# A change to a kernel

A Trainium2 kernel in raw Bass. Each change is traced through the code before it is run; then its result is given, and at the end why.

## The inputs

From the reference program:

~~~python
kernel_name = 'mk_hybrid_d2_jaxref_r4_5d9b63'
~~~

The reference program's inputs, by name, type and shape:

~~~text
L0_attn_a_x: float32 [8, 512, 256]
L0_attn_a_W_q: float32 [256, 256]
L0_attn_a_W_k: float32 [256, 256]
L0_attn_a_W_v: float32 [256, 256]
L0_attn_a_W_o: float32 [256, 256]
L0_attn_a_W_down_kv: float32 [256, 64]
L0_attn_a_W_up_k: float32 [64, 256]
L0_attn_a_W_up_v: float32 [64, 256]
L0_attn_b_Wqkv: float32 [256, 768]
L0_attn_b_Wo: float32 [256, 256]
L0_ffn_Wg: float32 [256, 256]
L0_ffn_bg: float32 [256]
L0_ffn_We: float32 [8, 256, 256]
L0_ffn_be: float32 [8, 256]
L1_attn_a_qkv_w: float32 [768, 256]
L1_attn_a_out_w: float32 [256, 256]
L1_attn_a_out_b: float32 [256]
L1_attn_b_w_dk: float32 [256, 128]
L1_attn_b_b_dk: float32 [128]
L1_attn_b_w_dv: float32 [256, 128]
L1_attn_b_b_dv: float32 [128]
L1_attn_b_w_uk: float32 [128, 256]
L1_attn_b_b_uk: float32 [256]
L1_attn_b_w_uv: float32 [128, 256]
L1_attn_b_b_uv: float32 [256]
L1_attn_b_w_o: float32 [256, 256]
L1_attn_b_b_o: float32 [256]
L1_ffn_Wr: float32 [256, 8]
L1_ffn_W1: float32 [8, 256, 1024]
L1_ffn_W2: float32 [8, 1024, 256]
~~~

## The kernel

This version passes the check below. Parts that the changes do not touch are left out, as marked.

~~~python
from contextlib import ExitStack
import numpy as np
import concourse.bass as bass
from concourse import mybir
F32, BF16 = mybir.dt.float32, mybir.dt.bfloat16
I32, U32 = mybir.dt.int32, mybir.dt.uint32
ALU, ACT, AX = mybir.AluOpType, mybir.ActivationFunctionType, mybir.AxisListType
P = 128
NB, S, D = 8, 512, 256
H, HD = 16, 16
E = 8
F = 1024
# ... lines 13 to 15 left out
def apart(eng, value, held):
    if isinstance(value, int):
        return value
    value = eng.to_reg(value)
    eng.wait_ge(held, 16)
    return value
# ... lines 22 to 33 left out
    slot, back, weight = (g[n][:, t0:t0 + nt] for n in ("slot", "back", "weight"))
    te, wg, bg, nmr, loaded = g["te"][half], g["wg"], g["bg"], g["nmr"], g["gate_loaded"]
# ... lines 36 to 38 left out
        def sb(name, shape, dt):
            return ctx.enter_context(nc.sbuf_tensor(f"{g['layer']}r{half}_{name}", shape, dt))
        def sem(name):
            return nc.alloc_semaphore(f"{g['layer']}r{half}_{name}")
        psT = ctx.enter_context(nc.psum_tensor(f"{g['layer']}r{half}_turned", [P, 2, S], F32))
        psL = ctx.enter_context(nc.psum_tensor(f"{g['layer']}r{half}_logits", [P, 2, LP, 2, D], F32))
        psR = ctx.enter_context(nc.psum_tensor(f"{g['layer']}r{half}_ranks", [P, nt, E], F32))
        psC = ctx.enter_context(nc.psum_tensor(f"{g['layer']}r{half}_totals", [P, nt, E], F32))
# ... lines 47 to 52 left out
            first = sb("first", [P, nt], U32)
# ... lines 54 to 135 left out
            def normalise(q):
                if capacity:
                    return
                for t in range(4):
                    i = q * 4 + t
                    act.activation(XN[:, i + t0, :], X[:, i + t0, :], ACT.Identity, bias=nmr[:, bass.ds(i + t0, 1)],
                                   scale=RSTD[:, 0, bass.ds(i + t0, 1)]).then_inc(xn_ready, 1)
# ... lines 143 to 182 left out
            def normalise(q):
                if not capacity:
                    return
                for t in range(4):
                    i = t0 + q * 4 + t
                    dve.tensor_scalar(XN[:, i, :], X[:, i, :], MV[:, i, 0:1], RSTD[:, 0, bass.ds(i, 1)],
                                      ALU.subtract, ALU.mult).then_inc(xn_ready, 1)
# ... lines 190 to 295 left out
def experts_small(nc, g, half, alongside):
    te, we, be, xe, ye = g["te"][half], g["we"], g["be"], g["xe"][half], g["ye"][half]
    RING = 8
    with ExitStack() as ctx:
        def sb(name, shape, dt):
            return ctx.enter_context(nc.sbuf_tensor(f"{g['layer']}x{half}_{name}", shape, dt))
        def sem(name):
            return nc.alloc_semaphore(f"{g['layer']}x{half}_{name}")
        psT = ctx.enter_context(nc.psum_tensor(f"{g['layer']}x{half}_turned", [P, 2, S], F32))
        psY = ctx.enter_context(nc.psum_tensor(f"{g['layer']}x{half}_results", [P, 2, S], F32))
# ... lines 306 to 312 left out
        def tile_experts(engine, b):
            _, at = nc.values_load_multi_w_load_instructions(te[0:1, bass.ds(b * RING, RING)], engines=[engine], min_val=0,
# ... lines 315 to 339 left out
        def _(pe):
# ... lines 341 to 356 left out
            def ring(b, more):
                at = tile_experts(mybir.EngineType.PE, b)
# ... lines 359 to 384 left out
        def _(dve):
# ... lines 386 to 391 left out
            def ring(b):
                at = tile_experts(mybir.EngineType.DVE, b)
# ... lines 394 to 401 left out
        st = ctx.enter_context(nc.sbuf_tensor(f"{g['layer']}s_st", [P, 4, 6], F32))
        relu_done, added, bns_done = (nc.alloc_semaphore(f"{g['layer']}s_{n}") for n in ("relu_done", "added", "bns_done"))
# ... lines 404 to 427 left out
def experts_large(nc, g, ins, last_layer):
# ... lines 429 to 431 left out
    with ExitStack() as ctx:
        def sb(name, shape, dt):
            return ctx.enter_context(nc.sbuf_tensor(f"{g['layer']}x_{name}", shape, dt))
        def sem(name):
            return nc.alloc_semaphore(f"{g['layer']}x_{name}")
        psT = ctx.enter_context(nc.psum_tensor(f"{g['layer']}x_turned", [P, 2, S], F32))
        psH = ctx.enter_context(nc.psum_tensor(f"{g['layer']}x_inner", [P, 3, S], F32))
        psY = ctx.enter_context(nc.psum_tensor(f"{g['layer']}x_results", [P, 2, S], F32))
# ... lines 440 to 493 left out
        def _(pe):
# ... lines 495 to 526 left out
            def pair(j, more):
# ... lines 528 to 539 left out
        def _(act):
# ... lines 541 to 553 left out
            def pair(j, more):
# ... lines 555 to 564 left out
        def _(dve):
# ... lines 566 to 579 left out
            def pair(j):
# ... lines 581 to 599 left out
def global_tensors(nc, ctx):
    def sb(name, shape, dt):
        return ctx.enter_context(nc.sbuf_tensor(name, shape, dt))
    g = {"X": sb("X", [P, NT, D], F32), "MV": sb("MV", [P, NT, 2], F32), "RSTD": sb("RSTD", [P, 2, NT], F32),
         "ident": sb("ident_sb", [P, P], F32), "identb": sb("identb", [P, P], BF16), "eps": sb("eps", [P, 1], F32),
         "before": sb("before", [P, P], BF16), "ones": sb("ones", [P, P], BF16),
         "con_sb": sb("con_sb", [P, CON_WIDTH], F32),
         "cleared": nc.alloc_semaphore("cleared"),
         "xe": [nc.dram_tensor(f"dispatched{h}", [HALF_SLOTS, D], F32, kind="Internal").ap() for h in range(2)],
         "ye": [nc.dram_tensor(f"results{h}", [HALF_SLOTS, D], F32, kind="Internal").ap() for h in range(2)],
         "cap_xe": nc.dram_tensor("cap_dispatched", [CAP_SLOTS, D], F32, kind="Internal").ap(),
         "cap_ye": nc.dram_tensor("cap_results", [CAP_SLOTS + 1, D], F32, kind="Internal").ap()}
# ... lines 612 to 624 left out
def routed_layer(nc, g, ins, capacity, last_layer=False):
    with ExitStack() as ctx:
        def sb(name, shape, dt):
            return ctx.enter_context(nc.sbuf_tensor(f"{g['layer']}_{name}", shape, dt))
        g = dict(g, XN=sb("XN", [P, NT, D], F32), slot=sb("slot", [P, NT], I32), back=sb("back", [P, NT], I32),
# ... lines 630 to 632 left out
                 gate_loaded=nc.alloc_semaphore(f"{g['layer']}_gate_loaded"))
        scattered = [nc.alloc_semaphore(f"{g['layer']}_scattered{h}") for h in range(2)]
        first, second = range(HALF_TILES), range(HALF_TILES, NT)
# ... lines 636 to 647 left out
        loaded = nc.alloc_semaphore(f"{g['layer']}_weights_loaded")
        gathered_early = nc.alloc_semaphore(f"{g['layer']}_gathered_early")
        gathered = [nc.alloc_semaphore(f"{g['layer']}_gathered{i}") for i in range(8)]
# ... lines 651 to 676 left out
def prepare(nc, g, w, folded):
# ... lines 678 to 682 left out
    with ExitStack() as ctx:
        X, MV = g["X"], g["MV"]
        before = ctx.enter_context(nc.sbuf_tensor("before_f", [P, P], F32))
# ... lines 686 to 689 left out
        kb = ctx.enter_context(nc.sbuf_tensor("fold_kb", [P, 2], F32))
# ... lines 691 to 694 left out
        def sem(name):
            return nc.alloc_semaphore(f"fold_{name}")
        loaded = {n: sem(f"{n}_loaded") for n in ("a", "c", "d")}
# ... lines 698 to 773 left out
        def _(dve):
# ... lines 775 to 782 left out
            dve.tensor_tensor(vb[:, :], psF[:, 0, 2:4], t["buv"][:, :], ALU.add).then_inc(bias_done, 1)
            dve.tensor_tensor(kb[:, :], psF[:, 0, 0:2], t["buk"][:, :], ALU.add).then_inc(bias_done, 1)
            dve.wait_ge(bias_done, 2)
            dve.tensor_copy(vbw[:, :, :], vb[:, :].unsqueeze(2).to_broadcast([P, 2, P])).then_inc(bias_done, 1)
            dve.wait_ge(xb_ready, 1)
            dve.tensor_tensor(xb[:, :], psF[:, 7, 0:D], t["bo"][:, :], ALU.add).then_inc(bias_done, 1)
            dve.wait_ge(con_loaded, 48)
            dve.tensor_copy(g["identb"][:, :], g["ident"][:, :])
            dve.tensor_copy(g["before"][:, :], before[:, :])
def mha_layer(nc, g, ins, decay, scale, project_q, biased, aside=()):
    X, MV, RSTD = g["X"], g["MV"], g["RSTD"]
    ident, identb = g["ident"], g["identb"]
# ... lines 795 to 832 stand in the diff
    PREV = ["OT3", "aT0", "aT1", "Wo0", "Wo1"]
    assert USES == sorted(USES) and {n for _, n in USES} == {*PRO, *PREV, "OT0", "OT1", "OT2", "mT0", "mT1", "mT2", "mT3"}
    MID = [n for _, n in USES]
# ... lines 836 to 842 stand in the diff
        if tag == "first":
            return len(ORDER["pre"])
        if tag == "post":
            return base("last", NB - 1) + len(ORDER["last"])
        return (b - 1) * len(MID) + (len(ORDER["pre"]) + len(ORDER["first"]))
    def use(tag, b, name):
        return base(tag, b) + ORDER[tag].index(name)
# ... lines 850 to 858 left out
    with ExitStack() as ctx:
        def sb(name, shape, dt):
            return ctx.enter_context(nc.sbuf_tensor(f"{g['layer']}_{name}", shape, dt))
        def sem(name):
            return nc.alloc_semaphore(f"{g['layer']}_{name}")
        psA = ctx.enter_context(nc.psum_tensor(f"{g['layer']}_scores_q", [P, 3, S], F32))
        psB = ctx.enter_context(nc.psum_tensor(f"{g['layer']}_scores_k", [P, 2, S], F32))
        psO = ctx.enter_context(nc.psum_tensor(f"{g['layer']}_out_heads", [P, S], F32))
        psM = ctx.enter_context(nc.psum_tensor(f"{g['layer']}_work", [P, 2, S], F32))
        wk, wv, wo = (sb(n, [P, 2, D], F32) for n in ("wk", "wv", "wo"))
# ... lines 869 to 876 stand in the diff
        Vraw, Vaug = sb("Vraw", [P, 4, D], F32), sb("Vaug", [P, 4, H, 32], F32)
        mx, mr = sb("mx", [P, 2, 4, 4], F32), sb("mr", [P, 4, 4], F32)
        mp, mT = sb("mp", [P, 4, 3, 4], BF16), sb("mT", [12, S], BF16)
# ... lines 880 to 883 left out
        if decay:
            tab = sb("tab", [P, 2, S], F32)
# ... lines 886 to 888 left out
        else:
            tab = sb("tab", [P, 2, S], F32)
            sh = sb("sh", [P, 2, S], F32)
# ... lines 892 to 898 stand in the diff
        ones_set = sem("ones_set")
        root, rstd_done = sem("root"), sem("rstd_done")
        xn_ready = sem("xn_ready")
        xbias_done = sem("xbias_done")
        m_ready = sem("work_ready")
# ... lines 904 to 911 stand in the diff
        b_ready, exp_done = sem("b_ready"), sem("exp_done")
        e_ready, e_exp, sel_done = sem("e_ready"), sem("e_exp"), sem("sel_done")
        vaug_done, pv_done, o_taken = sem("vaug_done"), sem("pv_done"), sem("o_taken")
# ... lines 915 to 917 left out
        tiles = {"wq": wq, "wk": wk, "wv": wv, "wo": wo, "tab": tab}
        if decay:
            tiles["corr"] = corr
# ... lines 921 to 972 stand in the diff
                for v in range(NV):
# ... lines 974 to 1017 stand in the diff
        def _(pe):
            def work(tag, b, nb, name):
                m, before = bank(tag, b, name), emptied(tag, b, name) - 1
                if not (isinstance(before, int) and before == 0):
                    pe.wait_ge(m_taken[m], before)
                kind, n = name[:-1], int(name[-1])
                if name in ("k0", "aT0", "Wo0"):
                    first, second = {"k0": ("xT0", "xT1"), "aT0": ("OT3", "OT3"), "Wo0": ("aT0", "aT1")}[name]
                    if bank(tag, b, first) not in (m, bank(tag, b, second)):
                        pe.wait_ge(m_taken[bank(tag, b, first)], emptied(tag, b, first))
                    if bank(tag, b, second) != m:
                        pe.wait_ge(m_taken[bank(tag, b, second)], emptied(tag, b, second))
                if kind == "xT":
                    pe.wait_ge(xn_ready, (nb + 1) * XN)
                    for t in range(4):
                        src = xn[:, t, n * P:(n + 1) * P]
# ... lines 1034 to 1057 left out
                elif kind == "Wo":
                    for t in range(2):
                        for c in range(2):
                            tok = (2 * n + t) * P
                            last = pe.matmul(psM[:, m, t * D:(t + 1) * D], attnT[:, c, tok:tok + P], wo[:, c, :],
                                             start=(c == 0), stop=(c == 1))
                last.then_inc(m_ready, 1)
# ... lines 1065 to 1071 stand in the diff
                hh = 4 * (grp % 2) + h
                pe.matmul(psA[:, A_BANK[k], :], QS[0:96, 0, c, hh, qt * P:(qt + 1) * P],
                          KS[0:96, NV - 1, c, hh, :], start=True, stop=True).then_inc(a_ready, 1)
            def exp_scores(b, s):
                grp, kt, h = s // 16, s // 4 % 4, s % 4
# ... lines 1077 to 1092 left out
                if decay and h == 3:
                    kk = s // 4
# ... lines 1095 to 1100 left out
                    last.then_inc(e_ready, 1)
            def value_sums(b, kk):
                grp, kt = kk // 4, kk % 4
                if kk == 0:
                    pe.wait_ge(vaug_done, b + 1)
                if kt == 0 and not (isinstance(b, int) and b * 4 + grp < 1):
                    pe.wait_ge(o_taken, b * 4 + grp)
                pe.wait_ge(sel_done if decay else exp_done, (b * 16 + (kk + 1)) * (2 if decay else 4))
                if decay and kt:
                    for h in range(4):
                        pe.matmul(psO[32 * h:32 * h + 32, kt * P:(kt + 1) * P], Vaug[:, kt, 4 * grp + h, :],
# ... lines 1112 to 1118 stand in the diff
                                         low[:, kk % 2, h, :], start=False, stop=False)
                last.then_inc(pv_done, 1)
            for name in ORDER["pre"][:-1]:
                if name in ("k0", "q0", "v0"):
                    pe.wait_ge(loaded_by[f"w{name[0]}"], 16)
                work("pre", 0, 0, name)
# ... lines 1125 to 1131 left out
            pe.wait_ge(ones_set, 1 + NV)
            pe.wait_ge(loaded_by["wo"], 16)
            def body(tag, b):
                for s in range(64):
                    grp, o = divmod(s, 16)
                    exp_scores(b, s)
                    if o % 4 == PV_AT:
                        if s > PV_AT:
                            value_sums(b, s // 4 - 1)
                        elif tag != "first":
                            value_sums(b - 1, 15)
                    for ahead, of, a in groups(s, tag, A_AT):
                        max_scores(b + ahead, of, a)
                    for at, name in USES:
                        if at == s and name in ORDER[tag]:
# ... lines 1147 to 1153 stand in the diff
            for name in ORDER["post"]:
                work("post", NB, NB - 1, name)
        @block.scalar
        def _(act):
            act.activation(RSTD[:, 1, :], MV[:, :, 1], ACT.Sqrt, bias=g["eps"][:, :]).then_inc(root, 1)
            act.activation(warm[:, :], g["eps"][:, :], ACT.Exp)
            if biased:
                act.wait_ge(loaded_by["kb"], 16)
            def take(tag, b, nb, name):
                act.wait_ge(m_ready, use(tag, b, name) + 1)
                kind, n, m = name[:-1], int(name[-1]), bank(tag, b, name)
                if kind == "xT":
                    if not project_q and not (isinstance(nb, int) and nb == 0):
# ... lines 1167 to 1180 stand in the diff
                    ins_ = act.copy(Vraw[:, 2 * n:2 * n + 2, :].rearrange("p t d -> p (t d)"), psM[:, m, :])
                elif kind == "mT":
                    grp = nb * 4 + n
                    if not (isinstance(grp, int) and grp == 0):
                        act.wait_ge(rows_loaded, grp * (16 * ROW_DMAS))
                    ins_ = act.copy(mT[:, :], psM[:, m, :].bitcast(BF16)[0:12, 0:S])
                else:
                    ins_ = act.copy(attnT[:, n, :], psM[:, m, :])
                ins_.then_inc(m_taken[m], 1)
# ... lines 1190 to 1196 stand in the diff
                if v == 0 and f"{o}{c}" in PRO:
                    take("pre", 0, 0, f"{o}{c}")
                if i:
                    middle_part(0, i - 1)
            middle_part(0, NCH - 1)
            for name in ("v0", "v1", "mT0"):
                take("pre", 0, 0, name)
            def take_heads(b, grp):
                act.wait_ge(pv_done, b * 16 + (4 * grp + 4))
                n = b * 4 + grp
                act.copy(Osb[:, :], psO[:, :]).then_inc(o_taken, 1)
            def body(tag, b):
                for s in range(64):
# ... lines 1210 to 1218 stand in the diff
                        if not (isinstance(b, int) and b * 16 + kk < 2):
                            act.wait_ge(pv_done, b * 16 + (kk - 1))
                        act.activation(low[:, kk % 2, :, :].rearrange("p h q -> p (h q)"), psA[:, 2, :], ACT.Exp,
                                       scale=scale).then_inc(e_exp, 1)
                    if o == PV_AT + 1:
                        if grp:
                            take_heads(b, grp - 1)
                        elif tag != "first":
                            take_heads(b - 1, 3)
                    for at, name in USES:
                        if at + 1 == s and name in ORDER[tag] and name in BY_ACT:
                            nb = b - 1 if name in PREV else b + 1 if name in PRO + ["mT0"] else b
                            take(tag, b, nb, name)
                    if tag != "last":
                        for j in range(NCH):
# ... lines 1234 to 1240 stand in the diff
            for name in ("aT0", "aT1"):
                take("post", NB, NB - 1, name)
        @block.vector
        def _(dve):
# ... lines 1245 to 1247 left out
            def normalise(nb, t):
                i = nb * 4 + t
                if project_q:
                    dve.tensor_scalar(xn[:, t, :], X[:, i, :], MV[:, i, 0:1], RSTD[:, 0, bass.ds(i, 1)],
                                      ALU.subtract, ALU.mult).then_inc(xn_ready, 1)
                    return
                for c in range(2):
                    half = slice(c * P, (c + 1) * P)
                    dve.tensor_scalar(xn[:, t, half].rearrange("p (a y h) -> p h y a", a=8, y=2),
                                      X[:, i, half].rearrange("p (h y a) -> p h y a", y=2, a=8), MV[:, i, 0:1],
                                      RSTD[:, 0, bass.ds(i, 1)], ALU.subtract, ALU.mult).then_inc(xn_ready, 1)
# ... lines 1259 to 1265 stand in the diff
                cnt = nb * NCH + (j - 1)
                if not (isinstance(cnt, int) and cnt <= 0):
                    dve.wait_ge(r1_done, apart(dve, cnt, loaded))
                if decay:
                    dve.tensor_tensor(fc[:, j % 2, :], src, tab[:, v, :], ALU.mult).then_inc(rot_done, 1)
# ... lines 1271 to 1283 stand in the diff
                if a == 0 and not (isinstance(nb, int) and nb * 4 + grp < 2):
                    dve.wait_ge(ms_done, apart(dve, nb * 16 + 4 * (grp - 1), loaded))
                qt, h = divmod(a, 4)
                if decay:
                    if not (isinstance(nb, int) and nb * 64 + k < 2):
                        dve.wait_ge(a_done, apart(dve, nb * 64 + (k - 1), loaded))
# ... lines 1290 to 1293 left out
            def split_maxima(tag, b, nb, grp):
                n = nb * 4 + grp
                dve.wait_ge(a_done, (n + 1) * NAG)
# ... lines 1297 to 1328 left out
            def add_out(tag, b, nb, name):
                j = int(name[-1])
                n, m = use(tag, b, name), bank(tag, b, name)
                dve.wait_ge(m_ready, n + 1)
# ... lines 1333 to 1336 left out
                dve.tensor_tensor(xs, xs, psM[:, m, :].rearrange("p (t d) -> p t d", t=2), ALU.add).then_inc(m_taken[m], 1)
                dve.wait_ge(m_taken[m], apart(dve, emptied(tag, b, name), loaded))
                for t in range(2):
                    dve.bn_stats(st[:, t, :], X[:, i + t, :]).then_inc(bns_done, 1)
                dve.wait_ge(bns_done, apart(dve, nb * 4 + (2 * j + 2), loaded))
                for t in range(2):
                    dve.bn_aggr(mv[:, t, :], st[:, t, :]).then_inc(agg_done, 1)
                dve.wait_ge(agg_done, nb * 4 + (2 * j + 2))
                dve.tensor_copy(MV[:, bass.ds(i, 2), :], mv[:, :, :])
# ... lines 1346 to 1359 stand in the diff
                maxima(0, 0, a)
            split_maxima("pre", 0, 0, 0)
            for g in (1, 2):
# ... lines 1363 to 1375 stand in the diff
                        maxima(b + ahead, of, a)
                    for ahead, of, a in groups(s, tag, SPLIT_AT):
                        split_maxima(tag, b, b + ahead, of)
                    for at, name in USES:
                        if at + 1 == s and name in ORDER[tag] and name not in BY_ACT:
                            nb = b - 1 if name in PREV else b
                            (normalise_heads if name[:2] == "OT" else add_out)(tag, b, nb, name)
                    if tag != "last":
# ... lines 1384 to 1395 stand in the diff
        def _(pool):
            for v in range(NV):
                nc.gpsimd.memset(KS[96:99, v, :, :, :], 1.0).then_inc(ones_set, 1)
                pool.wait_ge(ones_set, v + 1)
            nc.gpsimd.memset(Vaug[:, :, :, 16:32], 1.0).then_inc(ones_set, 1)
            pool.wait_ge(ones_set, NV + 1)
            pool.wait_ge(loaded_by["xb" if biased else "tab"], 16)
            def add_bias(nb):
                pool.wait_ge(xn_ready, (nb + 1) * XN)
                xs = X[:, bass.ds(nb * 4, 4), :]
                nc.gpsimd.tensor_tensor(xs, xs, xb[:, :].unsqueeze(1).to_broadcast([P, 4, D]), ALU.add).then_inc(
                    xbias_done, 1)
# ... lines 1408 to 1414 stand in the diff
                lo = low[:, kk % 2, :, :]
                nc.gpsimd.affine_select(out=lo, in_=lo, compare_op=ALU.is_ge, fill=0.0, base=-1,
                                        pattern=[[0, 4], [1, P]], channel_multiplier=-1).then_inc(sel_done, 1)
            if biased:
                add_bias(0)
            def body(tag, b):
                for s in range(64):
                    if decay and s % 4 == 3:
                        select(b, s // 4)
                    if tag == "first" and s % 4 == 0 and ASIDE_FROM <= s < ASIDE_FROM + 4 * len(aside):
                        aside[(s - ASIDE_FROM) // 4](pool)
# ... lines 1426 to 1439 stand in the diff
    X, MV, RSTD, ident = g["X"], g["MV"], g["RSTD"], g["ident"]
    scale = 1.0 / D ** 0.5
    WI = 6
    with ExitStack() as ctx:
        def sb(name, shape):
            return ctx.enter_context(nc.sbuf_tensor(f"{g['layer']}_{name}", shape, F32))
        def ps(name, shape):
            return ctx.enter_context(nc.psum_tensor(f"{g['layer']}_{name}", shape, F32))
        def sem(name):
            return nc.alloc_semaphore(f"{g['layer']}_{name}")
# ... lines 1450 to 1458 left out
        loaded, root, rstd_done = sem("loaded"), sem("root"), sem("rstd_done")
# ... lines 1460 to 1525 left out
            def body(b, p, last=False):
                def ahead(i):
                    if not last:
                        work(b + 1, 1 - p, i)
                ahead(0)
                turn(b, 0)
                ahead(1)
                values(b, p, 0)
                scores(b, p, 2)
                turn(b, 1)
                ahead(2)
                values(b, p, 1)
                scores(b, p, 3)
                turn(b, 2)
                ahead(3)
                values(b, p, 2)
                ahead(4)
                turn(b, 3)
                ahead(5)
                if not last:
                    scores(b + 1, 1 - p, 0)
                values(b, p, 3)
                if not last:
                    scores(b + 1, 1 - p, 1)
# ... lines 1550 to 1557 left out
        def _(act):
            act.activation(RSTD[:, 1, :], MV[:, :, 1], ACT.Sqrt, bias=g["eps"][:, :]).then_inc(root, 1)
            def take(b, p, i):
                act.wait_ge(w_ready, b * WI + (i + 1))
                src = psW[:, i % 2, :]
# ... lines 1563 to 1594 left out
            def body(b, p, last=False):
                def ahead(i):
                    if not last:
                        take(b + 1, 1 - p, i)
                ahead(0)
                take_probs(b, 0)
                ahead(1)
                exps(b, 2)
                take_probs(b, 1)
                ahead(2)
                exps(b, 3)
                take_probs(b, 2)
                ahead(3)
                ahead(4)
                take_probs(b, 3)
                ahead(5)
                if not last:
                    exps(b + 1, 0)
                    exps(b + 1, 1)
# ... lines 1614 to 1621 left out
        def _(dve):
# ... lines 1623 to 1626 left out
            def normalise(b, p):
                if not (isinstance(b, int) and b < 2):
                    dve.wait_ge(w_ready, b * WI - 10)
                for t in range(4):
                    i = b * 4 + t
                    dve.tensor_scalar(xn[:, p, t, :], X[:, i, :], MV[:, i, 0:1], RSTD[:, 0, bass.ds(i, 1)],
                                      ALU.subtract, ALU.mult).then_inc(xn_ready, 1)
# ... lines 1634 to 1664 left out
            def body(b, p, more=True, last=False):
                maximum(b, 2)
                add_out(b, 0)
                maximum(b, 3)
                if more:
                    normalise(b + 2, p)
                add_out(b, 1)
                add_out(b, 2)
                if not last:
                    maximum(b + 1, 0)
                    maximum(b + 1, 1)
                add_out(b, 3)
# ... lines 1677 to 1693 left out
def hybrid_stack(nc, w, out):
    with ExitStack() as ctx:
        g = global_tensors(nc, ctx)
        folded = {n: nc.dram_tensor(f"folded_{n}", s, F32, kind="Internal").ap() for n, s in FOLDED.items()}
        experts_a = {"wg": w["gate_a"], "bg": w["gate_bias"], "we": w["we"], "be": w["be"]}
        experts_b = {"wg": w["gate_b"], "w1": w["w1"], "w2": w["w2"], "out": out}
        decay = {"load": [("wk", folded["a_wk"]), ("tab", w["decay_tab"]), ("wq", w["a_wq"]), ("wv", folded["a_wv"]),
# ... lines 1701 to 1730 left out
def tables():
# ... lines 1732 to 1737 left out
    decay = np.broadcast_to(np.stack([np.exp(.01 * (i - S / 2)), np.exp(-.01 * (i - S / 2))]), (P, 2, S))
# ... lines 1739 to 1784 left out
~~~

## The check

Each version is built for the chip and then run in the instruction-level simulator with its race detector on. The run must end, and the outputs must be finite and agree with the reference within bounds. A version can fail by a data race, a semaphore race, a deadlock, NaN or inf, wrong values, a read of memory that it has not written, or a refusal by the build. The simulator fills memory that was never written with NaN and refuses most reads of bytes that still belong to an earlier tile.

## Change 1, to the kernel above

~~~diff
--- before.py
+++ after.py
@@ -795,38 +795,35 @@
     NV = 2 if decay else 1
     NCH = 4 * NV
     NAG = 16
+    SPAN, SPLIT_BEFORE = (-26, -11), -10
     if decay:
-        MAXIMA_SPAN = [(-20, -9), (-22, -13), (-20, -9), (-21, -11)]
-        SPLIT_BEFORE, PV_AT, THIRD_AT = -9, 3, 1
-        USES = [(6, "OT3"), (7, "xT0"), (8, "xT1"), (10, "mT1"), (11, "aT0"), (12, "k0"), (13, "k1"), (15, "aT1"),
-                (16, "q0"), (19, "q1"), (21, "OT0"), (23, "Wo0"), (23, "Wo1"), (24, "v0"), (26, "mT2"), (28, "v1"),
-                (40, "OT1"), (41, "mT3"), (54, "OT2"), (58, "mT0")]
-        ROTATE_AT, FIRST_AT = [12, 13, 16, 17, 20, 21, 24, 25], [13, 14, 17, 18, 20, 21, 25, 26]
-        MIDDLE_AT = [15, 16, 19, 20, 21, 24, 28, 28]
+        PV_AT = 3
+        USES = [(0, "xT0"), (1, "xT1"), (3, "k0"), (5, "q0"), (7, "OT3"), (8, "mT1"), (10, "aT0"), (11, "k1"), (13, "q1"),
+                (14, "aT1"), (17, "Wo0"), (18, "Wo1"), (22, "OT0"), (24, "mT2"), (26, "v0"), (28, "v1"), (38, "OT1"),
+                (40, "mT3"), (54, "OT2"), (56, "mT0")]
+        ROTATE_AT, MIDDLE_AT = [6, 7, 9, 12, 15, 18, 21, 24], [12, 15, 18, 22, 25, 28, 31, 34]
     elif project_q:
-        MAXIMA_SPAN = [(-20, -9), (-24, -9), (-24, -12), (-21, -8)]
-        SPLIT_BEFORE, PV_AT, THIRD_AT = -8, 2, 1
-        USES = [(4, "OT3"), (5, "xT0"), (6, "xT1"), (7, "aT0"), (8, "k0"), (10, "mT1"), (12, "k1"), (13, "aT1"),
-                (14, "q0"), (16, "Wo0"), (17, "q1"), (19, "Wo1"), (20, "OT0"), (25, "v0"), (26, "mT2"), (28, "v1"),
-                (36, "OT1"), (42, "mT3"), (55, "OT2"), (58, "mT0")]
-        ROTATE_AT, FIRST_AT = [10, 13, 17, 24], [15, 19, 25, 27]
-        MIDDLE_AT = [17, 20, 28, 29]
+        PV_AT = 2
+        USES = [(0, "xT0"), (1, "xT1"), (3, "k0"), (5, "q0"), (6, "OT3"), (8, "mT1"), (10, "aT0"), (11, "k1"), (13, "q1"),
+                (14, "aT1"), (17, "Wo0"), (19, "Wo1"), (21, "OT0"), (24, "mT2"), (26, "v0"), (28, "v1"), (37, "OT1"),
+                (40, "mT3"), (53, "OT2"), (56, "mT0")]
+        ROTATE_AT, MIDDLE_AT = [6, 8, 14, 17], [13, 19, 25, 31]
     else:
-        MAXIMA_SPAN = [(-20, -9), (-24, -9), (-24, -11), (-21, -9)]
-        SPLIT_BEFORE, PV_AT, THIRD_AT = -9, 2, 2
-        USES = [(4, "OT3"), (5, "xT0"), (6, "xT1"), (7, "aT0"), (8, "k0"), (10, "mT1"), (11, "k1"), (13, "aT1"),
-                (16, "Wo0"), (19, "Wo1"), (20, "OT0"), (25, "v0"), (26, "mT2"), (28, "v1"), (36, "OT1"), (42, "mT3"),
-                (55, "OT2"), (57, "mT0")]
-        ROTATE_AT, FIRST_AT = [10, 13, 19, 24], [15, 19, 25, 27]
-        MIDDLE_AT = [17, 20, 29, 30]
-    A_AT = [[first + (last - first) * a // 15 for a in range(NAG)] for first, last in MAXIMA_SPAN]
+        PV_AT = 2
+        USES = [(0, "xT0"), (1, "xT1"), (3, "k0"), (6, "OT3"), (8, "mT1"), (10, "aT0"), (11, "k1"), (14, "aT1"),
+                (17, "Wo0"), (19, "Wo1"), (21, "OT0"), (24, "mT2"), (26, "v0"), (28, "v1"), (37, "OT1"), (40, "mT3"),
+                (53, "OT2"), (56, "mT0")]
+        ROTATE_AT, MIDDLE_AT = [6, 7, 14, 15], [13, 19, 25, 31]
+    assert SPAN[1] - SPAN[0] == NAG - 1
+    A_AT = [[SPAN[0] + a for a in range(NAG)]] * 4
+    NORMALISE_AT = 56
     SPLIT_AT = [[SPLIT_BEFORE]] * 4
     ASIDE_FROM = 32
     A_RING = 2 if decay else 3
     A_BANK = [a % A_RING for a in range(63)] + [1]
     A_LAST = [max(i for i in range(-64, a) if A_BANK[i % 64] == A_BANK[a]) for a in range(64)]
     ROW_DMAS = 3 * NV
-    PSLOTS = 4 if decay else 2
+    PSLOTS = 3 if decay else 2
     XN = 4 if project_q else 8
     KQ = ["k0", "k1"] + (["q0", "q1"] if project_q else [])
     PRO = ["xT0", "xT1"] + KQ + ["v0", "v1"]
@@ -836,7 +833,9 @@
     ORDER = {"pre": PRO + ["mT0"], "first": [n for n in MID if n not in PREV], "mid": MID,
              "last": [n for n in MID if n not in PRO + ["mT0"]], "post": PREV}
     BY_ACT = PRO + ["mT0", "mT1", "mT2", "mT3", "aT0", "aT1"]
-    CHAINS = [(o, c, v) for o in "kq" for c in range(2) for v in range(NV)]
+    CHAINS = [(o, c, v) for c in range(2) for o in "kq" for v in range(NV)]
+    HALF_CHAINS = NCH // 2
+    RING = 3 if decay else 4
     def base(tag, b):
         if tag == "pre":
             return 0
@@ -869,8 +868,8 @@
         wq = sb("wq", [P, 2, D], F32) if project_q else None
         xn, xnT = sb("xn", [P, 4, D], F32), sb("xnT", [P, 2, S], F32)
         f, fc = sb("f", [P, 2, S], F32), sb("fc", [P, 2, S], F32)
-        rr = sb("rr", [P, 2, S], F32)
-        parts = sb("parts", [P, 2, 3, S], BF16)
+        rr = sb("rr", [P, RING, S], F32)
+        parts = sb("parts", [P, RING, 3, S], BF16)
         QS = sb("QS", [99, NV, 2, 8, S], BF16)
         KS = sb("KS", [99, NV, 2, 8, S], BF16)
         probs = sb("probs", [P, PSLOTS, 4, S], F32)
@@ -892,7 +891,7 @@
         if biased:
             kb = sb("kb", [P, 2], F32)
             xb = sb("xb", [P, D], F32)
-        scr = nc.dram_tensor(f"{g['layer']}_parts_dram", [2, NV, 2, 3, P, S], BF16, kind="Internal").ap()
+        scr = nc.dram_tensor(f"{g['layer']}_parts_dram", [NB * 2 * NV * 2 * 3, P, S], BF16, kind="Internal").ap()
         loaded_by = {name: sem(f"{name}_loaded") for name, _ in ins["load"]}
         loaded = loaded_by["wk"]
         folded = sem("folded")
@@ -904,8 +903,8 @@
         m_taken = [sem(f"work_taken{i}") for i in range(2)]
         rot_done, sin_done, sum_done = sem("rot_done"), sem("sin_done"), sem("sum_done")
         p0_done, r1_done, p1_done, p2_done = (sem(n) for n in ("p0_done", "r1_done", "p1_done", "p2_done"))
-        scr_written = [sem(f"scr_written{i}") for i in range(2)]
-        half_loaded = [sem(f"half_loaded{i}") for i in range(2)]
+        scr_written = [sem(f"scr_written{i}") for i in range(RING)]
+        grp_loaded = [sem(f"group_loaded{i}") for i in range(4)]
         a_ready, a_done = sem("a_ready"), sem("a_done")
         ms_done = sem("max_split")
         rows_loaded = sem("rows_loaded")
@@ -921,52 +920,62 @@
         if biased:
             tiles["kb"], tiles["xb"] = kb, xb
         def wait_parts(eng, nb, j):
-            cnt = nb * (16 * NCH // 2) + 16 * (j // 2)
-            if not (isinstance(cnt, int) and cnt == 0):
-                eng.wait_ge(scr_written[j % 2], cnt)
-        def rotary_sums(eng, nb, pair):
-            for j in (pair, pair + 1) if not decay else ():
-                eng.wait_ge(rot_done, nb * 8 + (2 * j + 2))
-                eng.tensor_tensor(sh[:, j % 2, :], sh[:, j % 2, :], tab[:, 1, :], ALU.mult).then_inc(sin_done, 1)
-                eng.wait_ge(sin_done, nb * NCH + (j + 1))
-                eng.tensor_tensor(fc[:, j % 2, :], fc[:, j % 2, :], sh[:, j % 2, :], ALU.add).then_inc(sum_done, 1)
-        def leave_first(eng, nb, pair):
-            for j in (pair, pair + 1):
-                eng.wait_ge(p0_done, nb * NCH + (j + 1))
-                eng.tensor_tensor(rr[:, j % 2, :], fc[:, j % 2, :], parts[:, j % 2, 0, :], ALU.subtract).then_inc(r1_done, 1)
-        def leave_second(eng, nb, pair):
-            for j in (pair, pair + 1):
-                eng.wait_ge(p1_done, nb * NCH + (j + 1))
-                eng.tensor_tensor(parts[:, j % 2, 2, :], rr[:, j % 2, :], parts[:, j % 2, 1, :],
-                                  ALU.subtract).then_inc(p2_done, 1)
+            n = nb * NCH + j
+            if n >= RING:
+                eng.wait_ge(scr_written[n % RING], 16 * (n // RING))
+        def rotary_sums(eng, nb, j):
+            if decay:
+                return
+            eng.wait_ge(rot_done, nb * 8 + (2 * j + 2))
+            eng.tensor_tensor(sh[:, j % 2, :], sh[:, j % 2, :], tab[:, 1, :], ALU.mult).then_inc(sin_done, 1)
+            eng.wait_ge(sin_done, nb * NCH + (j + 1))
+            eng.tensor_tensor(fc[:, j % 2, :], fc[:, j % 2, :], sh[:, j % 2, :], ALU.add).then_inc(sum_done, 1)
+        def first_part(eng, nb, j):
+            if decay:
+                eng.wait_ge(rot_done, nb * 8 + (j + 1))
+            else:
+                eng.wait_ge(sum_done, nb * NCH + (j + 1))
+            wait_parts(eng, nb, j)
+            eng.tensor_copy(parts[:, (nb * NCH + j) % RING, 0, :], fc[:, j % 2, :]).then_inc(p0_done, 1)
+            eng.wait_ge(p0_done, nb * NCH + (j + 1))
+            eng.tensor_tensor(rr[:, (nb * NCH + j) % RING, :], fc[:, j % 2, :], parts[:, (nb * NCH + j) % RING, 0, :], ALU.subtract).then_inc(r1_done, 1)
+        def last_part(eng, nb, j):
+            eng.wait_ge(p1_done, nb * NCH + (j + 1))
+            eng.tensor_tensor(parts[:, (nb * NCH + j) % RING, 2, :], rr[:, (nb * NCH + j) % RING, :], parts[:, (nb * NCH + j) % RING, 1, :],
+                              ALU.subtract).then_inc(p2_done, 1)
         block = ctx.enter_context(nc.Block())
         @block.sync
         def _(sp):
             for name, src in ins["load"]:
                 sp.dma_start(tiles[name][:], src).then_inc(loaded_by[name], 16)
+            def part_of(nb, o, c, v):
+                return (((nb * 2 + "kq".index(o)) * NV + v) * 2 + c) * 3
             def write_parts(nb, j):
                 o, c, v = CHAINS[j]
                 sp.wait_ge(p2_done, nb * NCH + (j + 1))
-                sp.dma_start(scr["kq".index(o), v, c].rearrange("s p t -> p s t"), parts[:, j % 2, :, :]).then_inc(
-                    scr_written[j % 2], 16)
-            def load_keys(c):
+                sp.dma_start(scr[bass.ds(part_of(nb, o, c, v), 3)].rearrange("s p t -> p s t"), parts[:, (nb * NCH + j) % RING, :, :]).then_inc(
+                    scr_written[(nb * NCH + j) % RING], 16)
+            def load_group(nb, grp):
+                c, h0 = grp // 2, 4 * (grp % 2)
+                if not (isinstance(nb, int) and nb == 0):
+                    sp.wait_ge(b_ready, apart(sp, nb * 64 + (16 * grp - 48), loaded))
+                    if decay:
+                        sp.wait_ge(e_ready, nb * 16 + (4 * grp - 12))
+                for n in range(nb * NCH + c * HALF_CHAINS, nb * NCH + (c + 1) * HALF_CHAINS):
+                    sp.wait_ge(scr_written[n % RING], 16 * (n // RING + 1))
                 for v in range(NV):
                     for at, n in ((0, 3), (48, 2), (80, 1)):
-                        dst = KS[at:at + 16 * n, v, c, :, :].rearrange("p h t -> p (h t)")
-                        src = scr[0, v, c][0:n].rearrange("s (d h) t -> (s d) (h t)", d=16)
-                        sp.dma_start(dst, src).then_inc(half_loaded[c], 16)
-            def load_queries(c):
+                        dst = KS[at:at + 16 * n, v, c, h0:h0 + 4, :].rearrange("p h t -> p (h t)")
+                        src = scr[bass.ds(part_of(nb, "k", c, v), n)].rearrange("s (d h) t -> s d h t", d=16)
+                        src = src[:, :, h0:h0 + 4, :].rearrange("s d h t -> (s d) (h t)")
+                        sp.dma_start(dst, src).then_inc(grp_loaded[grp], 16)
                 for v in range(NV):
                     for part, (at, n) in enumerate(((0, 3), (48, 2), (80, 1))):
-                        dst = QS[at:at + 16 * n, v, c, :, :].rearrange("p h t -> p (h t)")
-                        one = scr[1, v, c][part].rearrange("(d h) t -> d (h t)", d=16)
-                        src = bass.AP(one.tensor, one.offset, [[0, n]] + [list(x) for x in one.ap])
-                        sp.dma_start(dst, src if n > 1 else one).then_inc(half_loaded[c], 16)
-            def load_half(nb, c):
-                for n in range(2):
-                    sp.wait_ge(scr_written[n], (nb + 1) * (16 * NCH // 2))
-                load_keys(c)
-                load_queries(c)
+                        dst = QS[at:at + 16 * n, v, c, h0:h0 + 4, :].rearrange("p h t -> p (h t)")
+                        one = scr[bass.ds(part_of(nb, "q", c, v) + part, 1)].rearrange("s (d h) t -> (s d) h t", d=16)
+                        one = one[:, h0:h0 + 4, :].rearrange("d h t -> d (h t)")
+                        src = one.unsqueeze(0).to_broadcast([n, 16, 4 * S]) if n > 1 else one
+                        sp.dma_start(dst, src).then_inc(grp_loaded[grp], 16)
             def max_rows(tag, b, nb, grp):
                 sp.wait_ge(m_taken[bank(tag, b, f"mT{grp}")], emptied(tag, b, f"mT{grp}"))
                 c, h0 = grp // 2, 4 * (grp % 2)
@@ -974,44 +983,32 @@
                     for s in range(3):
                         sp.dma_start(QS[96 + s:97 + s, v, c, h0:h0 + 4, :], mT[4 * s:4 * s + 4, :]).then_inc(
                             rows_loaded, 16)
-            for j in range(NCH // 2):
-                write_parts(0, j)
-            for n in range(2):
-                sp.wait_ge(scr_written[n], 16 * NCH // 4)
-            load_keys(0)
-            for j in range(NCH // 2, NCH):
-                write_parts(0, j)
-            for n in range(2):
-                sp.wait_ge(scr_written[n], 16 * NCH // 2)
-            load_queries(0)
+            for c in range(2):
+                for j in range(c * HALF_CHAINS, (c + 1) * HALF_CHAINS):
+                    write_parts(0, j)
+                load_group(0, 2 * c)
+                load_group(0, 2 * c + 1)
             max_rows("pre", 0, 0, 0)
             def body(tag, b):
                 if tag != "first":
-                    sp.wait_ge(b_ready, apart(sp, b * 64, loaded))
-                    if decay:
-                        sp.wait_ge(e_ready, b * 16)
-                load_half(b, 1)
+                    load_group(b, 3)
+                max_rows(tag, b, b, 1)
                 if tag == "last":
-                    for grp in (1, 2, 3):
-                        max_rows(tag, b, b, grp)
+                    max_rows(tag, b, b, 2)
+                    max_rows(tag, b, b, 3)
                     return
-                max_rows(tag, b, b, 1)
-                for c in range(2):
-                    sp.wait_ge(half_loaded[c], (b + 1) * (16 * 6 * NV))
-                cut = 6 if decay else 2
-                for j in range(cut):
+                for j in range(HALF_CHAINS):
                     write_parts(b + 1, j)
+                load_group(b + 1, 0)
                 max_rows(tag, b, b, 2)
-                for j in range(cut, NCH):
+                for j in range(HALF_CHAINS, NCH):
                     write_parts(b + 1, j)
-                sp.wait_ge(b_ready, apart(sp, b * 64 + 32, loaded))
-                if decay:
-                    sp.wait_ge(e_ready, b * 16 + 8)
-                load_half(b + 1, 0)
+                load_group(b + 1, 1)
                 max_rows(tag, b, b, 3)
+                load_group(b + 1, 2)
                 max_rows(tag, b, b + 1, 0)
             body("first", 0)
-            with sp.Fori(1, NB - 1) as b:
+            for b in range(1, NB - 1):
                 body("mid", b)
             body("last", NB - 1)
         @block.tensor
@@ -1065,7 +1062,7 @@
             def max_scores(nb, grp, a):
                 k = grp * NAG + a
                 if a == 0:
-                    pe.wait_ge(half_loaded[grp // 2], (nb + 1) * (16 * 6 * NV))
+                    pe.wait_ge(grp_loaded[grp], (nb + 1) * (16 * 6 * NV))
                 if not (isinstance(nb, int) and nb * 64 + A_LAST[k] < 0):
                     pe.wait_ge(a_done, nb * 64 + (A_LAST[k] + 1))
                 c, (qt, h) = grp // 2, divmod(a, 4)
@@ -1112,7 +1109,7 @@
                                   low[:, kk % 2, h, :], start=False, stop=False)
                 for h in range(4):
                     last = pe.matmul(psO[32 * h:32 * h + 32, :], Vaug[:, kt, 4 * grp + h, :],
-                                     probs[:, kk % PSLOTS, h, :], start=(kt == 0), stop=(kt == 3))
+                                     probs[:, (b * 16 + kk) % PSLOTS, h, :], start=(kt == 0), stop=(kt == 3))
                 if decay and not kt:
                     for h in range(4):
                         last = pe.matmul(psO[32 * h:32 * h + 32, 0:P], Vaug[:, kt, 4 * grp + h, :],
@@ -1147,7 +1144,7 @@
                             nb = b - 1 if name in PREV else b + 1 if name in PRO + ["mT0"] else b
                             work(tag, b, nb, name)
             body("first", 0)
-            with pe.Fori(1, NB - 1) as b:
+            for b in range(1, NB - 1):
                 body("mid", b)
             body("last", NB - 1)
             value_sums(NB - 1, 15)
@@ -1167,14 +1164,14 @@
                         act.wait_ge(rot_done, nb * 8)
                     ins_ = act.copy(xnT[:, n, :], psM[:, m, :])
                 elif kind in "kq":
-                    u = 2 * (kind == "q") + n
-                    cnt = nb * 8 + (2 * u - 2)
+                    cnt = nb * 8 + (4 * n + 2 * (kind == "q") - 2 if project_q else 4 * n - 6)
                     if not (isinstance(cnt, int) and cnt <= 0):
                         act.wait_ge(rot_done, cnt)
+                    slot = int(kind == "q") if project_q else n
                     if biased:
-                        ins_ = act.activation(f[:, n, :], psM[:, m, :], ACT.Identity, bias=kb[:, n:n + 1])
+                        ins_ = act.activation(f[:, slot, :], psM[:, m, :], ACT.Identity, bias=kb[:, n:n + 1])
                     else:
-                        ins_ = act.copy(f[:, n, :], psM[:, m, :])
+                        ins_ = act.copy(f[:, slot, :], psM[:, m, :])
                 elif kind == "v":
                     if not (isinstance(nb, int) and nb == 0):
                         act.wait_ge(vaug_done, nb)
@@ -1190,7 +1187,7 @@
             def middle_part(nb, j):
                 act.wait_ge(r1_done, nb * NCH + (j + 1))
                 wait_parts(act, nb, j)
-                act.copy(parts[:, j % 2, 1, :], rr[:, j % 2, :]).then_inc(p1_done, 1)
+                act.copy(parts[:, (nb * NCH + j) % RING, 1, :], rr[:, (nb * NCH + j) % RING, :]).then_inc(p1_done, 1)
             for name in ORDER["pre"][:2]:
                 take("pre", 0, 0, name)
             for i, (o, c, v) in enumerate(CHAINS):
@@ -1210,9 +1207,9 @@
                     grp, o = divmod(s, 16)
                     kk, h = s // 4, s % 4
                     if h == 0 and not (isinstance(b, int) and b * 16 + kk < PSLOTS):
-                        act.wait_ge(pv_done, b * 16 + (kk - PSLOTS + 1))
+                        act.wait_ge(pv_done, b * 16 + kk - PSLOTS + 1)
                     act.wait_ge(b_ready, b * 64 + (s + 1))
-                    act.activation(probs[:, kk % PSLOTS, h, :], psB[:, s % 2, :], ACT.Exp, scale=scale).then_inc(
+                    act.activation(probs[:, (b * 16 + kk) % PSLOTS, h, :], psB[:, s % 2, :], ACT.Exp, scale=scale).then_inc(
                         exp_done, 1)
                     if decay and h == 3:
                         act.wait_ge(e_ready, b * 16 + (kk + 1))
@@ -1234,7 +1231,7 @@
                             if MIDDLE_AT[j] == s:
                                 middle_part(b + 1, j)
             body("first", 0)
-            with act.Fori(1, NB - 1) as b:
+            for b in range(1, NB - 1):
                 body("mid", b)
             body("last", NB - 1)
             take_heads(NB - 1, 3)
@@ -1259,7 +1256,7 @@
             def rotate(tag, b, nb, j):
                 o, c, v = CHAINS[j]
                 if project_q or o == "k":
-                    of, src = f"{o}{c}", f[:, c, :]
+                    of, src = f"{o}{c}", f[:, int(o == "q") if project_q else c, :]
                 else:
                     of, src = f"xT{c}", xnT[:, c, :]
                 dve.wait_ge(m_taken[bank(tag, b, of)], apart(dve, emptied(tag, b, of), loaded))
@@ -1271,13 +1268,6 @@
                 else:
                     dve.stream_shuffle(sh[:, j % 2, :], src, [i ^ 8 for i in range(32)]).then_inc(rot_done, 1)
                     dve.tensor_tensor(fc[:, j % 2, :], src, tab[:, 0, :], ALU.mult).then_inc(rot_done, 1)
-            def first_part(nb, j):
-                if decay:
-                    dve.wait_ge(rot_done, nb * 8 + (j + 1))
-                else:
-                    dve.wait_ge(sum_done, nb * NCH + (j + 1))
-                wait_parts(dve, nb, j)
-                dve.tensor_copy(parts[:, j % 2, 0, :], fc[:, j % 2, :]).then_inc(p0_done, 1)
             def maxima(nb, grp, a):
                 k = grp * NAG + a
                 dve.wait_ge(a_ready, apart(dve, nb * 64 + (k + 1), loaded))
@@ -1346,14 +1336,16 @@
             for t in range(4):
                 normalise(0, t)
             dve.wait_ge(loaded_by["tab"], 16)
-            for j in range(0, NCH, 2):
+            for j in range(NCH):
                 rotate("pre", 0, 0, j)
-                rotate("pre", 0, 0, j + 1)
                 rotary_sums(dve, 0, j)
-                first_part(0, j)
-                first_part(0, j + 1)
-                leave_first(dve, 0, j)
-                leave_second(dve, 0, j)
+                first_part(dve, 0, j)
+                if j:
+                    last_part(dve, 0, j - 1)
+            last_part(dve, 0, NCH - 1)
+            dve.wait_ge(m_ready, use("pre", 0, "xT1") + 1)
+            for t in range(4):
+                normalise(1, t)
             if decay:
                 dve.wait_ge(loaded_by["corr"], 16)
             for a in range(NAG):
@@ -1363,13 +1355,13 @@
                 for a in range(NAG):
                     if 16 * g + A_AT[g][a] < 0:
                         maxima(0, g, a)
-            def body(tag, b):
+            def body(tag, b, more=True):
                 for s in range(64):
                     grp, o = divmod(s, 16)
-                    if s == 0 and tag != "last":
-                        dve.wait_ge(m_ready, base(tag, b))
-                    if s < 4 and tag != "last":
-                        normalise(b + 1, s)
+                    if s == NORMALISE_AT and more:
+                        dve.wait_ge(m_ready, use(tag, b, "xT1") + 1)
+                    if NORMALISE_AT <= s < NORMALISE_AT + 4 and more:
+                        normalise(b + 2, s - NORMALISE_AT)
                     if s == 2:
                         lay_values(tag, b)
                     for ahead, of, a in groups(s, tag, A_AT):
@@ -1384,12 +1376,10 @@
                         for j in range(NCH):
                             if ROTATE_AT[j] == s:
                                 rotate(tag, b, b + 1, j)
-                            if FIRST_AT[j] == s:
-                                first_part(b + 1, j)
             body("first", 0)
-            with dve.Fori(1, NB - 1) as b:
-                body("mid", b)
-            body("last", NB - 1)
+            for b in range(1, NB - 1):
+                body("mid", b, b < NB - 2)
+            body("last", NB - 1, False)
             for name in ("OT3", "Wo0", "Wo1"):
                 (normalise_heads if name[:2] == "OT" else add_out)("post", NB, NB - 1, name)
         @block.gpsimd
@@ -1408,7 +1398,7 @@
             def select(b, kk):
                 kt = kk % 4
                 pool.wait_ge(exp_done, apart(pool, b * 64 + (4 * kk + 4), loaded))
-                diag = probs[:, kk % PSLOTS, :, kt * P:(kt + 1) * P]
+                diag = probs[:, (b * 16 + kk) % PSLOTS, :, kt * P:(kt + 1) * P]
                 nc.gpsimd.affine_select(out=diag, in_=diag, compare_op=ALU.is_ge, fill=0.0, base=0,
                                         pattern=[[0, 4], [-1, P]], channel_multiplier=1).then_inc(sel_done, 1)
                 pool.wait_ge(e_exp, apart(pool, b * 16 + (kk + 1), loaded))
@@ -1426,14 +1416,14 @@
                     if tag != "last":
                         if biased and s == 4:
                             add_bias(b + 1)
-                        for j in range(0, NCH, 2):
-                            if ROTATE_AT[j + 1] + 1 == s:
+                        for j in range(NCH):
+                            if ROTATE_AT[j] + 1 == s:
                                 rotary_sums(pool, b + 1, j)
-                                leave_first(pool, b + 1, j)
-                            if ROTATE_AT[j + 1] + 1 + THIRD_AT == s:
-                                leave_second(pool, b + 1, j)
+                                first_part(pool, b + 1, j)
+                            if MIDDLE_AT[j] + 1 == s:
+                                last_part(pool, b + 1, j)
             body("first", 0)
-            with pool.Fori(1, NB - 1) as b:
+            for b in range(1, NB - 1):
                 body("mid", b)
             body("last", NB - 1)
 def single_head_layer(nc, g, ins):
~~~

### Trace

1. Diff in order.
   - Schedules: `SPAN` (-26..-11), new `USES`, `ROTATE_AT`, `MIDDLE_AT`, `NORMALISE_AT`. `FIRST_AT` and `THIRD_AT` go. Decay `PSLOTS` goes 4 to 3.
   - `CHAINS` becomes c-outer. `HALF_CHAINS` and `RING` (3 decay, 4 otherwise) are new.
   - `rr` and `parts` get `RING` slots. `scr` gets one region per nb, operand, v and c.
   - Semaphores: `scr_written[RING]` and `grp_loaded[4]` replace `scr_written[2]` and `half_loaded[2]`.
   - `first_part` moves from Vector to Pool in the bodies. `last_part` and `load_group` are new.
   - The f slot and its `rot_done` count change, and `probs` is indexed by `b * 16 + kk`.
   - `normalise` runs two blocks ahead. Every `Fori` of `mha_layer` is unrolled.

2. Space. Decay: `rr` grows by one 2048 B slot and `parts` by one 3072 B slot, while `probs` loses 8192 B, so the total shrinks. Non-decay: +4096 +6144 = 10240 B. Its printed large tensors (X 32 KiB, QS and KS 16 KiB each, probs 16 KiB, parts 12 KiB and smaller ones) are far below 208 KiB. The total number of semaphores cannot be formed from the printed lines.

3. DRAM scratch. `part_of` = (((nb*2+o)*NV+v)*2+c)*3. With NV = 2 the maximum is (((7*2+1)*2+1)*2+1)*3 = 189, plus 3 = 192 = NB*2*NV*2*3. No region is reused, so the removed `half_loaded` waits in SP guarded nothing that remains. In the key source the s stride P*S equals 16 times the d stride 8*S, so `(s d)` merges, and `(h t)` is contiguous. The query source broadcasts to [n,16,2048] against a [16n,2048] destination, the same element count.

4. Could `load_group` overwrite rows still being read? For (nb, grp) it waits for `b_ready` at (nb-1)*64+16*grp+16, the last exp score of that group in the previous block, and in decay for `e_ready` at (nb-1)*16+4*grp+4. The maximum scores of that group precede these on the tensor queue, where matmuls complete in order. Closed. `grp_loaded` gains 6*NV*16 per load, matching the `max_scores` wait.

5. f slots. Project_q: chain order is k0, q0, k1, q1. Taking k1 reuses slot 0 and waits for `rot_done` nb*8+4*1+0-2 = nb*8+2, which is k0's rotations (two in either variant). Without project_q, k0 waits for nb*8-6 = (nb-1)*8+2, the first chain of the previous block. Both counts match. In the prologue ACT takes q0 before k1, while the tensor engine issues k0, k1, q0. If banks alternate, q0 needs only k0's bank, so nothing blocks; the body of `bank` is left out.

6. `xn`. `normalise(b + 2, ...)` at s = 56 waits for `use(tag, b, "xT1") + 1`, the last reader of xn for block b+1. The prologue covers 0 and 1, the first body 2, body 5 covers 7, and body 6 has more = False. Complete.

7. `probs` with three slots. At score 4*kk ACT waits for `pv_done` n-2, where n = b*16+kk, so value sum n-3 is finished. The tensor engine issues that sum at score 4*(kk-2)+3, earlier than 4*kk. The select, the exp and the matmul all index `(b * 16 + kk) % PSLOTS`. No overlap, no cycle.

8. Ring in the prologue, decay. Vector runs `first_part(dve, 0, j)` then `last_part(dve, 0, j - 1)`. At j = 3 the wait is `scr_written[0]` >= 16, from write 0, whose `last_part` ran at j = 1. At j = 6 it needs write 3, whose `last_part` ran at j = 4. The prologue proceeds.

9. Ring in the bodies, decay, on Pool. Does any `first_part` wait for a write whose `last_part` comes later in Pool's own stream? Pool issues `first_part(j)` at s = ROTATE_AT[j]+1 and `last_part(j)` at s = MIDDLE_AT[j]+1.
   - `first_part`: 7, 8, 10, 13, 16, 19, 22, 25.
   - `last_part`: 13, 16, 19, 23, 26, 29, 32, 35.
   - `first_part(j)` needs the write of chain j-3. j = 3 at 13 against `last_part(0)` at 13: the `for j` loop visits 0 first, fine. j = 4 at 16 against 16 and j = 5 at 19 against 19 are fine likewise.
   - j = 6 at 22 needs `last_part(3)`, which stands at 23, one step later.

10. Real numbers for that case in `body("first", 0)`. nb = 1, j = 6, n = 14: `eng.wait_ge(scr_written[n % RING], 16 * (n // RING))` is `scr_written[2] >= 64`. Writes on slot 2 before n = 14 are n = 2, 5, 8, 11, which is 4*16 = 64, so write 11 is required. Write 11 is nb 1, chain 3. SP issues it after `sp.wait_ge(p2_done, nb * NCH + (j + 1))` = 12. The twelfth `p2_done` comes from `last_part(pool, 1, 3)`, behind the blocked wait in Pool's program. No other engine increments `p2_done` in the body, since Vector's calls are only for nb = 0.

11. Could another increment satisfy the wait? `scr_written[2]` is incremented only by `write_parts` on slot 2, one increment of 16 each. It therefore stays at 48. Pool stops, SP stops at `write_parts(1, 3)`, and `sel_done` stops, so the value sums and then ACT starve. The same inversion recurs at j = 7 (25 against 26).

12. Non-decay: RING = 4 = NCH, so `first_part(nb, j)` needs chain j of block nb-1, finished in the previous body. Only the decay layer blocks.

13. Weighing. No printed line shows a certain race or wrong index before this point, and no new access sets a build rule against it. The cycle in step 10 holds on every schedule, because it lies in one engine's program order. The forecast is a hang in the decay layer's first body, whether found by the build or by the simulator.

Verdict before the run: it deadlocks (chance of passing: 3 in 100).

### Result

The version deadlocked.

~~~text
DeadlockException: Deadlock detected!
simulate(): machine quiescent with 46 timeline(s) still parked — deadlock:
  core 0 I-10968: parked on SemWait { wait: SyncWait { sync_type: semaphore, id: 125, ant_name: Some("decay_scr_written2"), wait_mode: sem_ge_imm, wait_value: Some(64), wait_reg: None }, receive_overhead_ns: 35 }
  core 0 I-1559: parked on SemWait { wait: SyncWait { sync_type: semaphore, id: 138, ant_name: Some("decay_sel_done"), wait_mode: sem_ge_imm, wait_value: Some(12), wait_reg: None }, receive_overhead_ns: 29 }
[cut]
~~~

## Trying a fix

Steps 9 to 11 found this fault. The message's wait on `decay_scr_written2` for 64 is step 10's `first_part(pool, 1, 6)`. The wait on `decay_sel_done` for 12 is likely `value_sums(0, 5)`, starved as step 11 says. Entries 3 and 4 of the decay `MIDDLE_AT` are too late.

~~~diff
--- before.py
+++ after.py
@@ -802,5 +802,5 @@
                 (14, "aT1"), (17, "Wo0"), (18, "Wo1"), (22, "OT0"), (24, "mT2"), (26, "v0"), (28, "v1"), (38, "OT1"),
                 (40, "mT3"), (54, "OT2"), (56, "mT0")]
-        ROTATE_AT, MIDDLE_AT = [6, 7, 9, 12, 15, 18, 21, 24], [12, 15, 18, 22, 25, 28, 31, 34]
+        ROTATE_AT, MIDDLE_AT = [6, 7, 9, 12, 15, 18, 21, 24], [12, 15, 18, 21, 24, 28, 31, 34]
     elif project_q:
         PV_AT = 2
~~~

Pool now issues `last_part` for chains 3 and 4 at steps 22 and 25, ahead of `first_part` for chains 6 and 7 in the same steps. Write 4 also stands behind `max_rows` of group 2, which needs the scalar engine's take of `mT2` at step 25. Nothing printed makes that take wait for Pool's step 25. No count or space changes. A race hidden behind the hang remains possible, mostly in left-out lines. Chance of passing: 85 in 100.

The patched version passed the check.

The run confirms that the hang is gone in the simulator and that the check finds no second fault behind it; the patched version was not run on a chip. The patch cures the fault: each wait for a slot now follows the `last_part` that frees it. It keeps the three-slot ring and gives up one step of the spacing of two middle parts. Moving `ROTATE_AT[6]` and `ROTATE_AT[7]` to 22 and 25 is another place by the same order (not run).

## Why change 1 failed

An engine must not wait for something that only a later instruction of its own program can release. The rule comes from the code's order and counts. Before the change Pool had no wait on `scr_written` in the bodies: `first_part` stood on Vector, and Pool issued `leave_second` of one pair before the `leave_first` that waits for the next pair's `p0_done`, so Vector's wait could not hold back the stage on Pool that frees the slot.

A chip would likely hang too: the Trainium skill's page on debugging hangs lists unsatisfiable semaphore waits as a cause (not run).

The trace in hindsight. The forecast was right, and steps 9 to 11 decided it. The second inversion, named at the end of step 11, is gone in the patched version too, where chain 7 stands at 25 and `last_part` of chain 4 at 25, visited first. Step 5 rested partly on the left-out body of `bank`, and step 2 could not count the semaphores. The pass of the patched version, with the same layout and ring code, settles both for the build and simulator, and agrees with step 12 that the other layers do not block.

To carry over. When stages of a ring move onto one engine, check in its issue order that the stage freeing a slot comes before the wait of the chain that reuses it, one ring length later, for every chain and each variant's ring size.
